# A change to a kernel

A Trainium2 kernel in raw Bass. Each change is traced through the code before it is run; then its result is given, and at the end why.

## The inputs

From the reference program:

~~~python
kernel_name = 'mk_prb_d4_jaxref_r4_b03d82'
~~~

The reference program's inputs, by name, type and shape:

~~~text
L0_attn_x: float32 [8, 512, 256]
L0_attn_time_decay: float32 [256]
L0_attn_time_first: float32 [256]
L0_attn_time_shift: float32 [1, 1, 256]
L0_attn_Wk: float32 [256, 256]
L0_attn_Wv: float32 [256, 256]
L0_attn_Wr: float32 [256, 256]
L0_attn_Wck: float32 [256, 1024]
L0_attn_Wcv: float32 [1024, 256]
L0_attn_Wcr: float32 [256, 256]
L0_attn_ln1_g: float32 [256]
L0_attn_ln1_b: float32 [256]
L0_attn_ln2_g: float32 [256]
L0_attn_ln2_b: float32 [256]
L0_ffn_input_ids: int32 [2, 128]
L0_ffn_gate_w: float32 [16, 256]
L0_ffn_gate_b: float32 [16]
L0_ffn_w13: float32 [16, 256, 256]
L0_ffn_w2: float32 [16, 256, 128]
L0_ffn_w13_s: float32 [256, 256]
L0_ffn_w2_s: float32 [256, 128]
L1_attn_Wq: float32 [256, 256]
L1_attn_Wk: float32 [256, 256]
L1_attn_Wv: float32 [256, 256]
L1_attn_Wo: float32 [256, 256]
L1_attn_gamma: float32 [16]
L1_attn_beta: float32 [16]
L1_ffn_weight: float32 [256, 256]
L1_ffn_alpha: float32 [1]
L1_ffn_bias: float32 [256]
L2_attn_W_qkvf: float32 [1024, 256]
L2_attn_W_conv: float32 [16, 16, 4]
L2_attn_W_proj: float32 [256, 256]
L2_attn_W_ff1: float32 [256, 1024]
L2_attn_W_ff2: float32 [1024, 256]
L2_attn_ln1_g: float32 [256]
L2_attn_ln1_b: float32 [256]
L2_attn_ln2_g: float32 [256]
L2_attn_ln2_b: float32 [256]
L2_ffn_router_w: float32 [8, 256]
L2_ffn_up_proj: float32 [8, 256, 512]
L2_ffn_down_proj: float32 [8, 256, 256]
L3_attn_W_qkv: float32 [256, 768]
L3_attn_b_qkv: float32 [768]
L3_attn_W_vconv: float32 [256, 3]
L3_ffn_gamma1: float32 [256]
L3_ffn_Wq: float32 [256, 256]
L3_ffn_bq: float32 [256]
L3_ffn_Wdown: float32 [256, 64]
L3_ffn_bdown: float32 [64]
L3_ffn_Wup: float32 [64, 512]
L3_ffn_bup: float32 [512]
L3_ffn_Wo: float32 [256, 256]
L3_ffn_bo: float32 [256]
L3_ffn_gamma2: float32 [256]
L3_ffn_Wg: float32 [256, 8]
L3_ffn_bg: float32 [8]
L3_ffn_We: float32 [8, 256, 256]
~~~

## The kernel

This version passes the check below. Parts that the changes do not touch are left out, as marked.

~~~python
from contextlib import ExitStack
import concourse.bass as bass
from concourse import mybir
F32 = mybir.dt.float32
ALU = mybir.AluOpType
ACT = mybir.ActivationFunctionType
AX = mybir.AxisListType
P = 128
B, T, D = 8, 512, 256
KD = D // P
TT = T // P
NT = B * TT
LN_EPS = 1e-5
ONE = 1
DMA = 16
class Room:
    def __init__(self, nc, stack, phase):
        self.nc, self.stack, self.phase = nc, stack, phase
        self.sems = []
        stack.callback(self.clear)
    def block(self):
        nc = self.nc
        for n, sem in enumerate(self.sems):
# ... lines 24 to 32 left out
    def sb(self, name, *shape):
        return self.stack.enter_context(self.nc.sbuf_tensor(f"{self.phase}_{name}", [P, *shape], F32))
    def ps(self, name, *shape):
        return self.stack.enter_context(self.nc.psum_tensor(f"{self.phase}_{name}", [P, *shape], F32))
    def sem(self, name):
        self.sems.append(self.stack.enter_context(self.nc.semaphore(f"{self.phase}_{name}")))
        return self.sems[-1]
# ... lines 40 to 46 left out
    def __init__(self, nc, room, name, keep, eps=None):
        self.nc, self.neg_half = nc, keep.neg_half
        self.eps = keep.eps if eps is None else eps
        self.always = keep.always
        self.stats = room.sb(f"{name}_stats", TT, 6)
        self.moments = room.sb(f"{name}_moments", TT, 2)
        self.var_eps = room.sb(f"{name}_var_eps", TT)
        self.rstd = room.sb(f"{name}_rstd", TT)
        self.stats_done = room.sem(f"{name}_stats_done")
        self.moments_done = room.sem(f"{name}_moments_done")
        self.eps_added = room.sem(f"{name}_eps_added")
        self.rstd_done = room.sem(f"{name}_rstd_done")
# ... lines 59 to 80 left out
    def __init__(self, room, name, banks):
        self.ps = room.ps(name, banks, T)
        self.is_filled = [room.sem(f"{name}_filled{n}") for n in range(banks)]
        self.is_freed = [room.sem(f"{name}_freed{n}") for n in range(banks)]
        self.place = {}
    def take(self, *work):
        use, n = divmod(len(self.place), len(self.is_filled))
        self.place[work] = n, use
# ... lines 89 to 105 left out
RATIO_MAX = 1e24
WAVES0 = ((0, 3), (3, B))
WAVE_TILES = tuple((end - first) * TT * TOP0 + EXPERTS0 - 1 for first, end in WAVES0)
LIST_AT = (0, -(-WAVE_TILES[0] // 4) * 4)
TILES0 = LIST_AT[1] + WAVE_TILES[1]
MOST_TILES = max(WAVE_TILES)
HIDE = -3e38
class Routing:
    def __init__(self, nc, room, keep, wave):
        self.nc, self.keep, self.wave = nc, keep, wave
        first, end = WAVES0[wave]
        self.tiles = slice(TT * first, TT * end)
        self.c = c = TT * (end - first)
        self.work = [room.sb(f"work{n}", c * EXPERTS0) for n in range(2)]
        self.picked = [room.sb(f"picked{n}", c, EXPERTS0) for n in range(TOP0)]
        self.either = room.sb("either", c, EXPERTS0)
        self.more = room.sb("more", EXPERTS0, c)
        self.best = room.sb("best", c)
        self.used = room.sb("used", 3, EXPERTS0)
        self.past = room.sb("past", -(-WAVE_TILES[wave] // 2), EXPERTS0)
        self.expert_of = room.sb("expert_of", MOST_TILES + 1)
        self.slot = room.sb("slot", TOP0, c)
        self.share = room.sb("share", TOP0, c)
        self.share_sum = room.sb("share_sum", c)
        self.step, self.counted = room.sem("route_step"), room.sem("counted")
        self.counts_read, self.slots_ready = room.sem("counts_read"), room.sem("slots_ready")
        self.experts_ready, self.weighed = room.sem("experts_ready"), room.sem("weighed")
        at = 0
        self.table = {}
        for name, size in (("rank", EXPERTS0), ("threshold", NT), ("tile", MOST_TILES),
                           ("again0", EXPERTS0 * TT * WAVES0[0][1]), ("again1", EXPERTS0 * TT * (B - WAVES0[1][0]))):
            self.table[name] = keep.counting[:, at:at + size]
            at += size
# ... lines 139 to 143 left out
        nc, step, c = self.nc, self.step, self.c
# ... lines 145 to 187 left out
    def vector_place(self, dve, between):
        nc, keep, step, c, used = self.nc, self.keep, self.step, self.c, self.used
        totals = self.work[0][:].rearrange("p (e t) -> p e t", e=EXPERTS0)
        over = self.work[1][:].rearrange("p (e t) -> p e t", e=EXPERTS0)
        place = self.work[1][:].rearrange("p (t e) -> p t e", e=EXPERTS0)
# ... lines 193 to 225 left out
        for n in range(TOP0):
            dve.wait_ge(step, ONE + 35 + 2 * n)
            nc.vector.tensor_tensor(self.either[:], self.picked[n][:], place, ALU.mult).then_inc(step, 1)
# ... lines 229 to 233 left out
        nc.vector.tensor_copy(keep.slot_int[:, :, self.tiles], self.slot[:]).then_inc(self.slots_ready, 1)
        between()
        half = -(-WAVE_TILES[self.wave] // 2)
        for n in range(2):
# ... lines 238 to 240 left out
            nc.vector.tensor_tensor(self.past[:, 0:m, :], self.by_expert(used[:, 1, :], m),
                                    self.table["tile"][:, half * n:half * n + m].rearrange("p (j a) -> p j a", a=1)
                                    .broadcast_to([P, m, EXPERTS0]), ALU.is_le).then_inc(step, 1)
# ... lines 244 to 249 left out
        end = WAVE_TILES[self.wave]
# ... lines 251 to 254 left out
        at = LIST_AT[self.wave]
        nc.vector.tensor_copy(keep.expert_int[:, at:at + end], self.expert_of[:, 0:end]).then_inc(self.experts_ready, 1)
        between()
    def vector_weigh(self, dve, between):
        nc, step, c = self.nc, self.weighed, self.c
        dve.wait_ge(self.step, ONE + 43)
        for n in range(TOP0):
# ... lines 262 to 267 left out
            nc.vector.tensor_reduce(self.share[:, n, :], self.either[:], AX.X, ALU.add).then_inc(step, 1)
            between()
        dve.wait_ge(step, ONE + 8)
        nc.vector.tensor_reduce(self.share_sum[:], self.share[:].rearrange("p n t -> p t n"), AX.X, ALU.add).then_inc(step, 1)
        between()
        dve.wait_ge(step, ONE + 9)
        nc.vector.reciprocal(self.share_sum[:], self.share_sum[:]).then_inc(step, 1)
        between()
        dve.wait_ge(step, ONE + 10)
        nc.vector.scalar_tensor_tensor(
            out=self.keep.gate0[:, :, self.tiles], in0=self.share[:], scalar=ROUTE_SCALE,
            in1=self.share_sum[:].rearrange("p (a t) -> p a t", a=1).broadcast_to([P, TOP0, c]),
# ... lines 280 to 285 stand in the diff
        room = Room(nc, stack, "p0")
        ident, x_res, rows, scan = keep.ident, keep.x_res, keep.rows0, keep.scan
        w_kvr = room.sb("w_kvr", KD, 3 * D)
        w_gate = room.sb("w_gate", KD, EXPERTS0)
        gate_b = room.sb("gate_b", EXPERTS0)
        w13s = room.sb("w13s", KD, 2 * INTER0)
        w2s = room.sb("w2s", D)
# ... lines 293 to 301 stand in the diff
        hidden = room.sb("hidden", T)
        ps_x = room.ps("ps_x", KD, T)
        ps_h = room.ps("ps_h", KD, T)
        ps_k = room.ps("ps_k", KD, T)
        ps_v = room.ps("ps_v", KD, T)
# ... lines 307 to 309 left out
        weights_in, cols_in, x_in = room.sem("weights_in"), room.sem("cols_in"), room.sem("x_in")
        xn_saved, v_saved, r_saved = room.sem("xn_saved"), room.sem("v_saved"), room.sem("r_saved")
        setup_done = room.sem("setup_done")
        xn_ready, hn_ready = room.sem("xn_ready"), room.sem("hn_ready")
        xn_turned, hn_turned = room.sem("xn_turned"), room.sem("hn_turned")
        xnT_ready, hT_ready = room.sem("xnT_ready"), room.sem("hT_ready")
        projected = room.sem("projected")
        k_out, v_out, r_out = room.sem("k_out"), room.sem("v_out"), room.sem("r_out")
        gated, scores_ready, biased_ready = room.sem("gated"), room.sem("scores_ready"), room.sem("biased_ready")
        tables_in = room.sem("tables_in")
# ... lines 320 to 328 stand in the diff
        def nothing():
# ... lines 330 to 337 stand in the diff
            for dst, src in ((w_kvr[:], io.l0_w_kvr),
                             (w_gate[:], io.l0_w_gate), (gate_b[:], io.l0_gate_b), (w13s[:], io.l0_w13s),
                             (w2s[:], io.l0_w2s)):
# ... lines 341 to 377 stand in the diff
                dve.wait_ge(scores_ready, ONE + i + 1)
                nc.vector.tensor_tensor(keep.biased[:, batch(i), :], keep.scores[:, batch(i), :],
                                        gate_b[:].rearrange("p (a e) -> p a e", a=1).broadcast_to([P, TT, EXPERTS0]),
# ... lines 381 to 394 stand in the diff
                    norms(i + 1)
# ... lines 396 to 398 left out
                if i == WAVE_END - 1:
                    dve.wait_ge(tables_in, ONE + 2 * DMA)
                    dve.wait_ge(setup_done, ONE + 5)
# ... lines 402 to 407 left out
        def _(pool):
            def scatter(first, last):
                for t in range(first, last):
                    for n in range(TOP0):
                        nc.gpsimd.indirect_dma_start(
                            io.sorted0_scratch, bass.IndirectOffsetOnAxis(ap=keep.slot_int[:, n, t:t + 1], axis=0),
                            rows[:, t, :], None).then_inc(keep.scattered0[0], DMA)
# ... lines 415 to 425 left out
        def _(act):
            act.wait_ge(keep.always, 1)
            def clear_list(n):
                first, last = (0, LIST_AT[1], TILES0)[n:n + 2]
                act.dma_start(io.sorted0_scratch[P * first:P * last].rearrange("(a p) d -> p a d", p=P),
                              keep.zero[:].rearrange("p (a d) -> p a d", a=1).broadcast_to([P, last - first, D])
                              ).then_inc(keep.zeroed0[n], DMA)
            act.wait_ge(cols_in, ONE + DMA)
            act.wait_ge(setup_done, ONE + 5)
# ... lines 435 to 442 stand in the diff
                act.wait_ge(up_done, ONE + i)
                nc.scalar.copy(xnT[:], ps_x[:]).then_inc(xnT_ready, 1)
# ... lines 445 to 456 stand in the diff
                                     ACT.Sigmoid).then_inc(scores_ready, 1)
                act.wait_ge(up_done, ONE + i + 1)
                act.wait_ge(hidden_ready, ONE + i)
# ... lines 460 to 469 stand in the diff
            for i in range(1, B):
# ... lines 471 to 477 left out
        def _(pe):
            pe.wait_ge(weights_in, ONE + 5 * DMA)
            pe.wait_ge(setup_done, ONE + 5)
            def turn_rows(i):
                pe.wait_ge(xn_ready, ONE + i + 1)
# ... lines 483 to 485 left out
                for k in range(KD):
                    for t in range(TT):
                        last = nc.tensor.transpose(ps_x[:, k, t * P:(t + 1) * P], rows[:, TT * i + t, k * P:(k + 1) * P], ident[:])
                last.then_inc(xn_turned, 1)
                pe.wait_ge(hn_ready, ONE + i + 1)
                pe.wait_ge(r_out, ONE + i)
                for k in range(KD):
                    for t in range(TT):
                        last = nc.tensor.transpose(ps_h[:, k, t * P:(t + 1) * P], hn[:, t, k * P:(k + 1) * P], ident[:])
                last.then_inc(hn_turned, 1)
            def products(i):
                pe.wait_ge(hT_ready, ONE + i + 1)
                pe.wait_ge(silu_ready, ONE + i)
                pe.wait_ge(hidden_ready, ONE + i)
                for n, ps in enumerate((ps_k, ps_v, ps_h)):
                    if n == 1:
# ... lines 502 to 509 stand in the diff
                    for k in range(KD):
# ... lines 511 to 513 left out
                pe.wait_ge(k_out, ONE + i + 1)
                for m in range(2):
                    for k in range(KD):
                        last = nc.tensor.matmul(ps_k[:, m, :], w13s[:, k, m * INTER0:(m + 1) * INTER0], xnT[:, k, :],
                                                start=(k == 0), stop=(k == KD - 1))
                last.then_inc(up_done, 1)
            def shared_down(i):
                pe.wait_ge(hidden_ready, ONE + i + 1)
                pe.wait_ge(v_out, ONE + i + 1)
# ... lines 523 to 535 left out
                    routing.tensor_count(pe, totals, upto)
            shared_down(B - 1)
# ... lines 538 to 544 stand in the diff
    with ExitStack() as stack:
        room = Room(nc, stack, "p1")
        ident, scan = keep.ident, keep.scan
        w_expert = room.sb("w_expert", EXPERTS0, 2 * 2 * INTER0 + D)
        sorted_in = [room.sb(f"sorted_in{n}", PER_LOAD0, D) for n in range(2)]
        sortedT = [room.sb(f"sortedT{n}", KD, P) for n in range(2)]
        silu_g = [room.sb(f"silu_g{n}", INTER0) for n in range(2)]
# ... lines 552 to 559 stand in the diff
        expert_in = room.sem("expert_in")
# ... lines 561 to 567 stand in the diff
        @block.tensor
        def _(pe):
# ... lines 570 to 612 left out
        def _(sp):
# ... lines 614 to 616 left out
            for g in range(LOADS0 + 2):
# ... lines 618 to 626 left out
                if g >= 2:
                    done = tiles0_of(g - 2)
                    sp.wait_ge(*side.when_freed("down", done[-1]))
                    at, n = P * done[0], len(done)
# ... lines 631 to 635 left out
        def _(pool):
            pool.wait_ge(routing.slots_ready, ONE + 1)
            pool.wait_ge(keep.zeroed0[1], DMA)
            for t in range(TT * WAVES0[1][0], NT):
                for n in range(TOP0):
                    nc.gpsimd.indirect_dma_start(
                        io.sorted0_scratch, bass.IndirectOffsetOnAxis(ap=keep.slot_int[:, n, t:t + 1], axis=0),
# ... lines 643 to 678 stand in the diff
                h = half_step()
                if h in due:
                    hide(next(tiles))
                return h
            routing.vector_pick(dve, half_step)
            for _ in range(6):
                half_step()
# ... lines 686 to 688 left out
            while pace() is not None:
                pass
            for j in tiles:
                hide(j)
        @block.scalar
        def _(act):
# ... lines 695 to 705 left out
            def hidden_columns(j):
# ... lines 707 to 709 left out
                nc.scalar.copy(hiddenT[j % 2][:], side.bank("hidden", j)[:, 0:P]).then_inc(side.freed("hidden", j), 1)
            def y_rows(j):
# ... lines 712 to 715 left out
                nc.scalar.copy(y_out[g % 2][:, j % PER_LOAD0, :], side.bank("down", j)[:, 0:D]).then_inc(side.freed("down", j), 1)
# ... lines 717 to 725 left out
def layer0_mix(nc, io, keep):
    FF = 4 * D
    NF = FF // P
    with ExitStack() as stack:
        room = Room(nc, stack, "p2")
        ident, x_res, rows, scan = keep.ident, keep.x_res, keep.rows0, keep.scan
# ... lines 732 to 734 left out
        cols = room.sb("cols", KD, 4)
        bonus = room.sb("bonus", KD)
        ones = room.sb("ones", 1)
        v_sb = room.sb("v_sb", KD, T)
        r_sb = room.sb("r_sb", KD, T)
# ... lines 740 to 747 left out
        hT = room.sb("hT", KD, T + 1)
# ... lines 749 to 752 left out
        weights_in, cols_in, setup_done = room.sem("weights_in"), room.sem("cols_in"), room.sem("setup_done")
# ... lines 754 to 763 left out
        def own_rows(i, n, t):
            return TT * TOP0 * (i % 2) + TT * n + t
# ... lines 766 to 834 left out
        def _(sp):
            def load_batch(i):
                sp.wait_ge(y_ready, ONE + i)
                sp.dma_start(v_sb[:], io.v_scratch[i]).then_inc(v_in, DMA)
                sp.dma_start(r_sb[:], io.r_scratch[i]).then_inc(r_in, DMA)
            def load_rows(i):
                sp.wait_ge(x1_ready, ONE + 2 * i)
                sp.dma_start(xn[:], io.xn_scratch[i]).then_inc(xn_in, DMA)
            sp.dma_start(cols[:], io.l0_cols2).then_inc(cols_in, DMA)
# ... lines 844 to 854 left out
        def _(pool):
# ... lines 856 to 871 left out
            def gather(i):
                if i >= 2:
                    pool.wait_ge(combined, ONE + i - 1)
                for n in range(TOP0):
# ... lines 876 to 882 stand in the diff
            read_q(1)
# ... lines 884 to 891 left out
        def _(dve):
            dve.wait_ge(cols_in, ONE + DMA)
            nc.vector.tensor_copy(hT[:, :, 0:1], cols[:, :, 2:3]).then_inc(setup_done, 1)
            nc.vector.memset(total[:, :, 0:1], 0.0).then_inc(setup_done, 1)
            nc.vector.memset(ones[:], 1.0).then_inc(setup_done, 1)
            def values(i):
                dve.wait_ge(q_read, ONE + i + 1)
                dve.wait_ge(v_in, ONE + DMA * (i + 1))
                nc.vector.reciprocal(inv[:], inv[:]).then_inc(chain, 1)
# ... lines 901 to 904 left out
                nc.vector.reciprocal(den[:], den[:]).then_inc(chain, 1)
# ... lines 906 to 922 left out
                nc.vector.tensor_tensor(y[:], y[:], r_sb[:], ALU.mult).then_inc(y_ready, 1)
# ... lines 924 to 935 left out
            def measure(i):
# ... lines 937 to 939 left out
                xb = x_res[:, TT * i:TT * (i + 1), :]
                nc.vector.tensor_tensor(xb, xb, x1[:], ALU.add).then_inc(x1_added, 1)
            def finish(i):
                for half in range(2):
                    dve.wait_ge(rr_ready, ONE + 2 * i + half + 1)
                    dve.wait_ge(*side.when_filled("kv", i, half))
                    nc.vector.tensor_tensor(halves(rr, half), side.bank("kv", i, half), halves(rr, half),
# ... lines 947 to 950 left out
                xb = x_res[:, TT * i:TT * (i + 1), :]
                nc.vector.tensor_tensor(xb, xb, rr[:], ALU.add).then_inc(batch_done, 1)
            def combine(i):
                dve.wait_ge(batch_done, ONE + i + 1)
                dve.wait_ge(gathered[i], DMA * TOP0 * TT)
                for n in range(TOP0):
                    if n:
                        dve.wait_ge(part_combined, ONE + (TOP0 - 1) * i + n)
# ... lines 959 to 965 stand in the diff
            values(0)
            new_rows(0)
# ... lines 968 to 983 left out
        def _(act):
            act.wait_ge(cols_in, ONE + DMA)
            nc.scalar.activation(bonus[:], cols[:, :, 3], ACT.Exp).then_inc(setup_done, 1)
            act.wait_ge(setup_done, ONE + 4)
            def rows_normalised(i):
# ... lines 989 to 992 left out
                for t in range(TT):
                    last = nc.scalar.activation(hn[:, t, :], x1[:, t, :], ACT.Identity, bias=neg_mean[:, 1, t:t + 1],
                                                scale=ln.rstd[:, t:t + 1])
                last.then_inc(hn_ready, 1)
            def columns(i):
# ... lines 998 to 1000 left out
                for k in range(KD):
                    act.wait_ge(*side.when_filled("hn", i, k))
                    nc.scalar.activation(hT[:, k, 1:T + 1], side.bank("hn", i, k), ACT.Identity, bias=cols[:, k, 1:2],
                                         scale=cols[:, k, 0:1]).then_inc(side.freed("hn", i, k), 1)
# ... lines 1005 to 1037 left out
HEADS, HD = 16, 16
PER_BLOCK = P // HD
SLOT = 32
# ... lines 1041 to 1047 left out
def layer1(nc, io, keep):
    with ExitStack() as stack:
        room = Room(nc, stack, "a1")
        ident, x_res = keep.ident, keep.x_res
# ... lines 1052 to 1055 left out
        bias = room.sb("bias", D)
# ... lines 1057 to 1079 left out
        v_sb = [room.sb(f"v_sb{n}", TT, HEADS, SLOT) for n in range(2)]
# ... lines 1081 to 1091 left out
        xn_ready, bias_added = room.sem("xn_ready"), room.sem("bias_added")
# ... lines 1093 to 1560 left out
NEG = -1e30
# ... lines 1562 to 1566 left out
        room = Room(nc, stack, "a2")
        ident, x_res = keep.ident, keep.x_res
# ... lines 1569 to 1571 left out
        cols = room.sb("cols", KD, 2)
# ... lines 1573 to 1576 left out
        hT = [room.sb(f"hT{n}", KD, T) for n in range(2)]
# ... lines 1578 to 1583 left out
        v_sb = room.sb("v_sb", TT, HEADS, SLOT)
# ... lines 1585 to 1605 left out
        xn_ready, xn_saved, hn_ready = room.sem("xn_ready"), room.sem("xn_saved"), room.sem("hn_ready")
# ... lines 1607 to 2265 left out
        room = Room(nc, stack, "b2")
        ident, x_res = keep.ident, keep.x_res
# ... lines 2268 to 2271 left out
        cols = room.sb("cols", KD, 2)
# ... lines 2273 to 2275 left out
        rows = room.sb("rows", NT, D)
# ... lines 2277 to 2279 left out
        hT = room.sb("hT", KD, T)
# ... lines 2281 to 2296 left out
        slot_int = stack.enter_context(nc.sbuf_tensor("b2_slot_int", [P, 2, NT], mybir.dt.int32))
# ... lines 2298 to 2593 left out
            def place():
                dve.wait_ge(*side.when_filled("count"))
                totals = side.bank("count")[:, 0:NE].rearrange("p (t e) -> p t e", e=EXPERTS2)
                upto = side.bank("count")[:, NE:2 * NE].rearrange("p (t e) -> p t e", e=EXPERTS2)
                nc.vector.tensor_copy(running[:], totals.rearrange("p t e -> p e t")).then_inc(route_step, 1)
                dve.wait_ge(route_step, ONE + 17)
                flat = running[:].rearrange("p e t -> p (e t)")
                nc.vector.tensor_tensor_scan(more[:].rearrange("p e t -> p (e t)"), counting[:, AGAIN], flat, 0.0,
                                             ALU.mult, ALU.add).then_inc(route_step, 1)
                dve.wait_ge(route_step, ONE + 18)
                full = more[:, :, NT - 1:NT].broadcast_to([P, EXPERTS2, NT])
                limits = counting[:, THRESHOLD].rearrange("p (a n) -> p a n", a=1).broadcast_to([P, EXPERTS2, NT])
                nc.vector.tensor_tensor(running[:], full, limits, ALU.is_gt).then_inc(route_step, 1)
                dve.wait_ge(route_step, ONE + 19)
                nc.vector.tensor_reduce(used[:, 0, :], running[:], AX.X, ALU.add).then_inc(route_step, 1)
                dve.wait_ge(route_step, ONE + 20)
                nc.vector.tensor_tensor_scan(used[:, 1, :], ones[:, 0:EXPERTS2], used[:, 0, :], 0.0,
                                             ALU.mult, ALU.add).then_inc(route_step, 1)
                dve.wait_ge(route_step, ONE + 21)
                nc.vector.tensor_tensor(used[:, 2, :], used[:, 1, :], used[:, 0, :], ALU.subtract).then_inc(route_step, 1)
                dve.wait_ge(route_step, ONE + 22)
                nc.vector.tensor_scalar(used[:, 2, :], used[:, 2, :], float(P), -1.0, ALU.mult, ALU.add).then_inc(route_step, 1)
                nc.vector.tensor_tensor(work[0][:], more[:].rearrange("p e t -> p t e"), totals, ALU.subtract).then_inc(route_step, 1)
                dve.wait_ge(route_step, ONE + 24)
                nc.vector.tensor_tensor(work[0][:], work[0][:], upto, ALU.add).then_inc(side.freed("count"), 1)
                dve.wait_ge(*side.when_freed("count"))
                nc.vector.tensor_tensor(work[0][:], work[0][:], by_expert(used[:, 2, :], NT), ALU.add).then_inc(route_step, 1)
                dve.wait_ge(route_step, ONE + 25)
                for n in range(2):
                    done = nc.vector.tensor_tensor(picked[n][:], picked[n][:], work[0][:], ALU.mult)
                done.then_inc(route_step, 1)
                dve.wait_ge(route_step, ONE + 26)
                for n in range(2):
                    done = nc.vector.tensor_reduce(slot[:, n, :], picked[n][:], AX.X, ALU.add)
                done.then_inc(route_step, 1)
                dve.wait_ge(route_step, ONE + 27)
                nc.vector.tensor_copy(slot_int[:], slot[:]).then_inc(slots_ready, 1)
                nc.vector.tensor_tensor(past[:], by_expert(used[:, 1, :], TILES2),
                                        counting[:, TILE].rearrange("p (j a) -> p j a", a=1).broadcast_to([P, TILES2, EXPERTS2]),
                                        ALU.is_le).then_inc(route_step, 1)
                dve.wait_ge(route_step, ONE + 28)
                nc.vector.tensor_reduce(expert_of[:], past[:], AX.X, ALU.add).then_inc(route_step, 1)
                dve.wait_ge(route_step, ONE + 29)
                nc.vector.tensor_scalar(expert_of[:], expert_of[:], float(EXPERTS2 - 1), None, ALU.min).then_inc(route_step, 1)
                dve.wait_ge(route_step, ONE + 30)
                nc.vector.tensor_copy(expert_int[:], expert_of[:]).then_inc(experts_ready, 1)
# ... lines 2640 to 2789 left out
def layer3(nc, io, keep):
    with ExitStack() as stack:
        room = Room(nc, stack, "c3")
        ident, x_res = keep.ident, keep.x_res
# ... lines 2794 to 2800 left out
        rows = room.sb("rows", 2 * D + EXPERTS3)
        cols = room.sb("cols", KD, 6)
# ... lines 2803 to 2855 left out
        shift_step, shift_ready, xn_ready = room.sem("shift_step"), room.sem("shift_ready"), room.sem("xn_ready")
# ... lines 2857 to 2874 left out
        TILES = PAIRS * TT
# ... lines 2876 to 2878 left out
        LAST = B - 1
# ... lines 2880 to 2888 left out
        def batch(i):
            return slice(TT * i, TT * (i + 1))
# ... lines 2891 to 3497 left out
        def _(act):
# ... lines 3499 to 3701 left out
            def h2_columns_half(half):
# ... lines 3703 to 3705 left out
                for m in range(KD):
                    last = nc.scalar.activation(h2T[:, m, 2 * half * P:(2 * half + 2) * P],
                                                side.bank("h2_half", half)[:, 2 * m * P:2 * (m + 1) * P], ACT.Copy,
                                                scale=gains[:, m, 1:2])
                last.then_inc(side.freed("h2_half", half), 1)
            def gates_half(half):
# ... lines 3712 to 3714 left out
                for t in (2 * half, 2 * half + 1):
                    last = nc.scalar.activation(gate_exp[:, t, :], neg_gate[:, t, :], ACT.Exp, bias=gate_min[:, t:t + 1],
                                                scale=-1.0, accum_out=gate_sum[:, t:t + 1])
# ... lines 3718 to 3739 left out
def build_program(nc, io):
    with ExitStack() as stack:
        keep = Names()
        room = Room(nc, stack, "all")
        keep.ident = room.sb("ident", P)
        keep.neg_half = room.sb("neg_half", 2 * P)
        keep.eps = room.sb("eps", TT)
        keep.always = room.sem("always")
        keep.zero, keep.zeroed = room.sb("zero", D), room.sem("zeroed")
        keep.scattered0 = [room.sem(f"scattered0_{n}") for n in range(2)]
        keep.scattered2 = room.sem("scattered2")
        keep.gathered0 = [room.sem(f"gathered0_{n}") for n in range(B)]
        keep.gathered2 = [room.sem(f"gathered2_{n}") for n in range(B)]
        keep.x_res = room.sb("x_res", NT, D)
        load_constants(nc, io, keep)
        with ExitStack() as layer0:
# ... lines 3756 to 3761 stand in the diff
            keep.gate0 = room0.sb("gate0", TOP0, NT)
            keep.counting = room0.sb("counting", EXPERTS0 + NT + MOST_TILES + EXPERTS0 * NT)
            keep.causal, keep.ones = room0.sb("causal", P), room0.sb("ones", P)
            keep.zeroed0 = [room0.sem(f"zeroed{n}") for n in range(2)]
# ... lines 3766 to 3773 left out
        room = Room(nc, stack, "constants")
# ... lines 3775 to 3788 left out
def kernel(**a):
# ... lines 3790 to 3797 left out
    def columns(*rows):
# ... lines 3799 to 3877 left out
    shapes.update(sorted_scratch=(TILES2 * P, D), y_scratch=(TILES2 * P, D),
                  sorted0_scratch=(TILES0 * P, D), y0_scratch=(TILES0 * P, D))
    dram.update({name: nc.dram_tensor(name, shape, F32).ap() for name, shape in shapes.items()})
    io = namedtuple("Dram", dram)(**dram)
# ... lines 3882 to 3884 left out
~~~

## The check

Each version is built for the chip and then run in the instruction-level simulator with its race detector on. The run must end, and the outputs must be finite and agree with the reference within bounds. A version can fail by a data race, a semaphore race, a deadlock, NaN or inf, wrong values, a read of memory that it has not written, or a refusal by the build. The simulator fills memory that was never written with NaN and refuses most reads of bytes that still belong to an earlier tile.

## Change 1, to the kernel above

~~~diff
--- before.py
+++ after.py
@@ -280,6 +280,41 @@
             op0=ALU.mult, op1=ALU.mult).then_inc(step, 1)
         between()
 CLEAR_BEHIND = (1, 5)
+TOGETHER = 2
+CHUNK = T // TOGETHER
+CHUNK_TILES = CHUNK // P
+SETS = B // TOGETHER
+EARLY_FROM, EARLY = SETS, ((4, 4, 6, 10, 12),) * 3 + ((0, 0, 6, 10, 0),)
+EARLY_HALVES = sum(sum(pieces) for pieces in EARLY)
+def sorted_tile(i, t):
+    group = SETS * (t // CHUNK_TILES) + i // TOGETHER
+    return TT * group + CHUNK_TILES * (i % TOGETHER) + t % CHUNK_TILES
+class Recurrence:
+    def __init__(self, nc, keep, step, first, end):
+        self.nc, self.keep, self.step, self.first = nc, keep, step, first // 2
+        self.halves = iter(range(first, end))
+    def grow(self, dve, t):
+        nc, scan, share, new = self.nc, self.keep.scan, self.keep.share, self.keep.new
+        if t > self.first:
+            dve.wait_ge(self.step, ONE + 5 * (t - self.first))
+        nc.vector.scalar_tensor_tensor(out=new[:, 0, :], in0=scan[:, t, :], scalar=1.0, in1=scan[:, t + 1, :],
+                                       op0=ALU.add, op1=ALU.mult).then_inc(self.step, 1)
+        nc.vector.scalar_tensor_tensor(out=new[:, 1, :], in0=share[:, 0, :], scalar=1.0, in1=share[:, 1, :],
+                                       op0=ALU.min, op1=ALU.add).then_inc(self.step, 1)
+    def settle(self, dve, t):
+        nc, scan, share, new = self.nc, self.keep.scan, self.keep.share, self.keep.new
+        dve.wait_ge(self.step, ONE + 5 * (t - self.first) + 2)
+        nc.vector.reciprocal(share[:, 0, :], new[:, 0, :]).then_inc(self.step, 1)
+        nc.vector.scalar_tensor_tensor(out=share[:, 1, :], in0=new[:, 0, :], scalar=1.0, in1=new[:, 1, :],
+                                       op0=ALU.min, op1=ALU.mult).then_inc(self.step, 1)
+        nc.vector.scalar_tensor_tensor(
+            out=scan[:, t + 1, :], in0=new[:, 0, :],
+            scalar=RATIO_MAX, in1=new[:, 1, :], op0=ALU.min, op1=ALU.mult).then_inc(self.step, 1)
+    def half_step(self, dve):
+        h = next(self.halves, None)
+        if h is not None:
+            (self.settle if h % 2 else self.grow)(dve, h // 2)
+        return h
 def layer0_project(nc, io, keep):
     WAVE_END = WAVES0[0][1]
     with ExitStack() as stack:
@@ -293,9 +328,11 @@
         cols = room.sb("cols", KD, 4)
         hn = room.sb("hn", TT, D)
         xnT = room.sb("xnT", KD, T)
-        hT = room.sb("hT", KD, T + 1)
-        k_sb = room.sb("k_sb", KD, T + 1)
-        dk = room.sb("dk", KD, T)
+        hT = room.sb("hT", KD, TOGETHER, CHUNK + 1)
+        h_edge = [room.sb(f"h_edge{n}", KD, B) for n in range(2)]
+        k_sb = room.sb("k_sb", KD * TOGETHER, CHUNK + 2)
+        k_edge = [room.sb(f"k_edge{n}", KD, B) for n in range(2)]
+        dk = room.sb("dk", KD * TOGETHER, CHUNK + 1)
         v_sb = room.sb("v_sb", KD, T)
         r_sb = room.sb("r_sb", KD, T)
         silu_g = room.sb("silu_g", T)
@@ -320,9 +357,21 @@
         dk_ready, decayed = room.sem("dk_ready"), room.sem("decayed")
         up_done, silu_ready = room.sem("up_done"), room.sem("silu_ready")
         hidden_ready, down_done, shared_added = room.sem("hidden_ready"), room.sem("down_done"), room.sem("shared_added")
+        step, share_set = room.sem("step"), room.sem("share_set")
+        recurrence = Recurrence(nc, keep, step, 0, EARLY_HALVES)
+        assert EARLY_HALVES % 2 == 0 and EARLY_HALVES // 2 < CHUNK
         block = room.block()
-        def x_tiles(i, t):
-            return x_res[:, TT * i + t, :]
+        def place(g):
+            return divmod(g, SETS)
+        def members(g):
+            first = TOGETHER * (g % SETS)
+            return slice(first, first + TOGETHER)
+        def times(g):
+            first = CHUNK_TILES * (g // SETS)
+            return slice(first, first + CHUNK_TILES)
+        def x_tiles(g, n):
+            chunk, which = place(g)
+            return x_res[:, TT * (TOGETHER * which + n // CHUNK_TILES) + CHUNK_TILES * chunk + n % CHUNK_TILES, :]
         def batch(i):
             return slice(TT * i, TT * (i + 1))
         totals, upto = ps_x[:, 0, 0:routing.c * EXPERTS0], ps_x[:, 1, 0:routing.c * EXPERTS0]
@@ -330,8 +379,11 @@
             pass
         @block.sync
         def _(sp):
-            def load_x(i):
-                sp.dma_start(x_res[:, batch(i), :], io.x[i]).then_inc(x_in, DMA)
+            def load_x(g):
+                chunk, which = place(g)
+                for i in range(members(g).start, members(g).stop):
+                    at = TT * i + CHUNK_TILES * chunk
+                    sp.dma_start(x_res[:, at:at + CHUNK_TILES, :], io.x[i][:, times(g), :]).then_inc(x_in, DMA)
             load_x(0)
             sp.dma_start(cols[:], io.l0_cols).then_inc(cols_in, DMA)
             n = 0
@@ -341,37 +393,54 @@
                 sp.dma_start(dst, src).then_inc(weights_in, DMA)
                 n += 1
             assert n == 5
-            def save(i):
-                sp.wait_ge(xn_ready, ONE + i + 1)
-                sp.dma_start(io.xn_scratch[i], rows[:, batch(i), :]).then_inc(xn_saved, DMA)
-                sp.wait_ge(v_out, ONE + i + 1)
-                sp.dma_start(io.v_scratch[i], v_sb[:]).then_inc(v_saved, DMA)
-                sp.wait_ge(r_out, ONE + i + 1)
-                sp.dma_start(io.r_scratch[i], r_sb[:]).then_inc(r_saved, DMA)
+            def save(g):
+                chunk, which = place(g)
+                columns = slice(CHUNK * chunk, CHUNK * (chunk + 1))
+                sp.wait_ge(xn_ready, ONE + g + 1)
+                for j in range(TOGETHER):
+                    at = TT * g + CHUNK_TILES * j
+                    sp.dma_start(io.xn_scratch[TOGETHER * which + j][:, times(g), :], rows[:, at:at + CHUNK_TILES, :]
+                                 ).then_inc(xn_saved, DMA)
+                sp.wait_ge(v_out, ONE + g + 1)
+                for j in range(TOGETHER):
+                    sp.dma_start(io.v_scratch[TOGETHER * which + j][:, :, columns], v_sb[:, :, j * CHUNK:(j + 1) * CHUNK]
+                                 ).then_inc(v_saved, DMA)
+                sp.wait_ge(r_out, ONE + g + 1)
+                for j in range(TOGETHER):
+                    sp.dma_start(io.r_scratch[TOGETHER * which + j][:, :, columns], r_sb[:, :, j * CHUNK:(j + 1) * CHUNK]
+                                 ).then_inc(r_saved, DMA)
             for i in range(B):
                 if i + 1 < B:
-                    sp.wait_ge(x_in, ONE + DMA * (i + 1))
+                    sp.wait_ge(x_in, ONE + DMA * TOGETHER * (i + 1))
                     load_x(i + 1)
                 if i == 1:
                     sp.dma_start(keep.counting[:], io.l0_counting).then_inc(tables_in, DMA)
                     sp.dma_start(keep.causal[:], io.causal).then_inc(tables_in, DMA)
                 save(i)
             for done in (xn_saved, v_saved, r_saved):
-                sp.wait_ge(done, ONE + DMA * B)
+                sp.wait_ge(done, ONE + DMA * TOGETHER * B)
         @block.vector
         def _(dve):
-            nc.vector.memset(k_sb[:, :, T:T + 1], 0.0).then_inc(setup_done, 1)
+            nc.vector.memset(k_sb[:], 0.0).then_inc(setup_done, 1)
             nc.vector.memset(keep.ones[:], 1.0).then_inc(setup_done, 1)
             nc.vector.memset(keep.expert_int[:], 0).then_inc(setup_done, 1)
             dve.wait_ge(cols_in, ONE + DMA)
-            nc.vector.tensor_copy(hT[:, :, 0:1], cols[:, :, 2:3]).then_inc(setup_done, 1)
+            nc.vector.tensor_copy(hT[:, :, :, 0], cols[:, :, 2:3].broadcast_to([P, KD, TOGETHER])).then_inc(setup_done, 1)
             nc.vector.memset(scan[:, 0, :], 0.0).then_inc(setup_done, 1)
+            nc.vector.memset(keep.share[:, 0, :], 1.0).then_inc(share_set, 1)
+            nc.vector.memset(keep.share[:, 1, :], 0.0).then_inc(share_set, 1)
+            def steps(i, piece):
+                if i >= EARLY_FROM:
+                    for _ in range(EARLY[i - EARLY_FROM][piece]):
+                        recurrence.half_step(dve)
             def norms(i):
-                dve.wait_ge(x_in, ONE + DMA * (i + 1))
+                dve.wait_ge(x_in, ONE + DMA * TOGETHER * (i + 1))
                 ln_a.vector_moments(dve, lambda t: x_tiles(i, t), i)
+                steps(i - 1, 0)
                 ln_a.vector_apply(dve, lambda t: x_tiles(i, t), lambda t: rows[:, TT * i + t, :], i).then_inc(xn_ready, 1)
                 dve.wait_ge(xn_ready, ONE + i + 1)
                 ln_b.vector_moments(dve, lambda t: rows[:, TT * i + t, :], i)
+                steps(i - 1, 1)
                 dve.wait_ge(hn_turned, ONE + i)
                 ln_b.vector_apply(dve, lambda t: rows[:, TT * i + t, :], lambda t: hn[:, t, :], i).then_inc(hn_ready, 1)
             def rest(i):
@@ -381,14 +450,21 @@
                                         ALU.add).then_inc(biased_ready, 1)
                 dve.wait_ge(k_out, ONE + i + 1)
                 dve.wait_ge(decayed, ONE + i)
-                nc.vector.tensor_tensor(dk[:], k_sb[:, :, 0:T], k_sb[:, :, 1:T + 1],
+                nc.vector.tensor_tensor(dk[:], k_sb[:, :, 0:CHUNK + 1], k_sb[:, :, 1:CHUNK + 2],
                                         ALU.subtract).then_inc(dk_ready, 1)
+                if i == EARLY_FROM:
+                    dve.wait_ge(decayed, ONE + SETS)
+                    dve.wait_ge(share_set, ONE + 2)
+                steps(i, 2)
                 dve.wait_ge(silu_ready, ONE + i + 1)
                 dve.wait_ge(down_done, ONE + i)
                 nc.vector.tensor_tensor(hidden[:], silu_g[:], ps_k[:, 1, :], ALU.mult).then_inc(hidden_ready, 1)
+                steps(i, 3)
                 dve.wait_ge(down_done, ONE + i + 1)
-                xb = x_res[:, batch(i), :].rearrange("p a d -> p (a d)")
-                nc.vector.tensor_tensor(xb, xb, ps_v[:].rearrange("p a d -> p (a d)"), ALU.add).then_inc(shared_added, 1)
+                xb = x_res[:].rearrange("p (b t) d -> p b (t d)", t=TT)[:, members(i), times(i).start * D:times(i).stop * D]
+                nc.vector.tensor_tensor(xb, xb, ps_v[:].rearrange("p a d -> p (a d)").rearrange("p (j x) -> p j x", j=TOGETHER),
+                                        ALU.add).then_inc(shared_added, 1)
+                steps(i, 4)
             norms(0)
             for i in range(B):
                 if i + 1 < B:
@@ -435,8 +511,16 @@
             def rows_turned(i):
                 act.wait_ge(hn_turned, ONE + i + 1)
                 act.wait_ge(projected, ONE + 3 * i)
+                chunk, which = place(i)
+                if chunk:
+                    act.wait_ge(hT_ready, ONE + i - SETS + 1)
+                    nc.scalar.copy(hT[:, :, :, 0], h_edge[(chunk - 1) % 2][:, :, members(i)])
                 for k in range(KD):
-                    last = nc.scalar.activation(hT[:, k, 1:T + 1], ps_h[:, k, :], ACT.Identity,
+                    turned = ps_h[:, k, :].rearrange("p (j c) -> p j c", j=TOGETHER)
+                    if chunk + 1 < TOGETHER:
+                        nc.scalar.activation(h_edge[chunk % 2][:, k, members(i)], turned[:, :, CHUNK - 1], ACT.Identity,
+                                             bias=cols[:, k, 1:2], scale=cols[:, k, 0:1])
+                    last = nc.scalar.activation(hT[:, k, :, 1:CHUNK + 1], turned, ACT.Identity,
                                                 bias=cols[:, k, 1:2], scale=cols[:, k, 0:1])
                 last.then_inc(hT_ready, 1)
                 act.wait_ge(xn_turned, ONE + i + 1)
@@ -445,12 +529,19 @@
             def results(i):
                 act.wait_ge(projected, ONE + 3 * i + 1)
                 act.wait_ge(dk_ready, ONE + i)
-                nc.scalar.copy(k_sb[:, :, 0:T], ps_k[:]).then_inc(k_out, 1)
+                chunk, which = place(i)
+                if chunk:
+                    act.wait_ge(k_out, ONE + i - SETS + 1)
+                    nc.scalar.copy(k_sb[:, :, 0].rearrange("p (k j) -> p k j", k=KD), k_edge[(chunk - 1) % 2][:, :, members(i)])
+                if chunk + 1 < TOGETHER:
+                    nc.scalar.copy(k_edge[chunk % 2][:, :, members(i)],
+                                   ps_k[:].rearrange("p k (j c) -> p k j c", j=TOGETHER)[:, :, :, CHUNK - 1])
+                nc.scalar.copy(k_sb[:, :, 1:CHUNK + 1], ps_k[:].rearrange("p k (j c) -> p (k j) c", j=TOGETHER)).then_inc(k_out, 1)
                 act.wait_ge(projected, ONE + 3 * i + 2)
-                act.wait_ge(v_saved, ONE + DMA * i)
+                act.wait_ge(v_saved, ONE + DMA * TOGETHER * i)
                 nc.scalar.copy(v_sb[:], ps_v[:]).then_inc(v_out, 1)
                 act.wait_ge(projected, ONE + 3 * i + 3)
-                act.wait_ge(r_saved, ONE + DMA * i)
+                act.wait_ge(r_saved, ONE + DMA * TOGETHER * i)
                 nc.scalar.activation(r_sb[:], ps_h[:], ACT.Sigmoid).then_inc(r_out, 1)
                 act.wait_ge(gated, ONE + i + 1)
                 nc.scalar.activation(keep.scores[:, batch(i), :], ps_x[:, 0, 0:TT * EXPERTS0].rearrange("p (t e) -> p t e", t=TT),
@@ -460,10 +551,13 @@
                 nc.scalar.activation(silu_g[:], ps_k[:, 0, :], ACT.Silu).then_inc(silu_ready, 1)
             def decays(i):
                 act.wait_ge(dk_ready, ONE + i + 1)
+                chunk, which = place(i)
+                first, end = (0 if chunk else 1), (CHUNK if chunk + 1 < TOGETHER else CHUNK + 1)
                 for k in range(KD):
-                    last = nc.scalar.activation(
-                        scan[:, 1:T + 1, B * k + i], dk[:, k, :],
-                        ACT.Exp, bias=cols[:, k, 3:4])
+                    out = scan[:, CHUNK * chunk + first:CHUNK * chunk + end, B * k + members(i).start:B * k + members(i).stop]
+                    last = nc.scalar.activation(out.rearrange("p t b -> p b t"),
+                                                dk[:, TOGETHER * k:TOGETHER * (k + 1), first:end],
+                                                ACT.Exp, bias=cols[:, k, 3:4])
                 last.then_inc(decayed, 1)
             rows_turned(0)
             results(0)
@@ -502,8 +596,8 @@
                         pe.wait_ge(shared_added, ONE + i)
                     for m in range(KD):
                         for k in range(KD):
-                            last = nc.tensor.matmul(ps[:, m, :], w_kvr[:, k, n * D + m * P:n * D + (m + 1) * P],
-                                                    hT[:, k, 0:T], start=(k == 0), stop=(k == KD - 1))
+                            last = nc.tensor.matmul(ps[:, m, :].rearrange("p (j c) -> p j c", j=TOGETHER), w_kvr[:, k, n * D + m * P:n * D + (m + 1) * P],
+                                                    hT[:, k, :, 0:CHUNK], start=(k == 0), stop=(k == KD - 1))
                     last.then_inc(projected, 1)
                 pe.wait_ge(xnT_ready, ONE + i + 1)
                 for t in range(TT):
@@ -538,7 +632,7 @@
 PER_LOAD0 = 4
 LOADS0 = -(-TILES0 // PER_LOAD0)
 FIRST_LIST_LOADS = LIST_AT[1] // PER_LOAD0
-HIDE_FROM, HIDE_EVERY = 80, (117, 20)
+HIDE_FROM, HIDE_EVERY = EARLY_HALVES + 80, (101, 20)
 def tiles0_of(load):
     return range(PER_LOAD0 * load, min(PER_LOAD0 * (load + 1), TILES0))
 def layer0_experts(nc, io, keep):
@@ -552,8 +646,6 @@
         hidden = [room.sb(f"hidden{n}", INTER0) for n in range(2)]
         hiddenT = [room.sb(f"hiddenT{n}", P) for n in range(2)]
         y_out = [room.sb(f"y_out{n}", PER_LOAD0, D) for n in range(2)]
-        new = room.sb("new", 2, KD * B)
-        share = room.sb("bounded", 2, KD * B)
         ps_totals, ps_upto = room.ps("ps_totals", T), room.ps("ps_upto", T)
         side = Ring(room, "side", 6)
         routing = Routing(nc, room, keep, 1)
@@ -561,7 +653,8 @@
         sorted_landed = [room.sem(f"sorted_landed{n}") for n in range(2)]
         y_stored = [room.sem(f"y_stored{n}") for n in range(2)]
         silu_ready = room.sem("silu_ready")
-        step, share_set = room.sem("step"), room.sem("share_set")
+        step = room.sem("step")
+        recurrence = Recurrence(nc, keep, step, EARLY_HALVES, 2 * T)
         block = room.block()
         totals, upto = (ps[:, 0:routing.c * EXPERTS0] for ps in (ps_totals, ps_upto))
         UP = 2 * INTER0
@@ -643,36 +736,15 @@
                         keep.rows0[:, t, :], None).then_inc(keep.scattered0[1], DMA)
         @block.vector
         def _(dve):
-            nc.vector.memset(share[:, 0, :], 1.0).then_inc(share_set, 1)
-            nc.vector.memset(share[:, 1, :], 0.0).then_inc(share_set, 1)
-            dve.wait_ge(share_set, ONE + 2)
-            def grow(t):
-                if t:
-                    dve.wait_ge(step, ONE + 5 * t)
-                nc.vector.scalar_tensor_tensor(out=new[:, 0, :], in0=scan[:, t, :], scalar=1.0, in1=scan[:, t + 1, :],
-                                               op0=ALU.add, op1=ALU.mult).then_inc(step, 1)
-                nc.vector.scalar_tensor_tensor(out=new[:, 1, :], in0=share[:, 0, :], scalar=1.0, in1=share[:, 1, :],
-                                               op0=ALU.min, op1=ALU.add).then_inc(step, 1)
-            def settle(t):
-                dve.wait_ge(step, ONE + 5 * t + 2)
-                nc.vector.reciprocal(share[:, 0, :], new[:, 0, :]).then_inc(step, 1)
-                nc.vector.scalar_tensor_tensor(out=share[:, 1, :], in0=new[:, 0, :], scalar=1.0, in1=new[:, 1, :],
-                                               op0=ALU.min, op1=ALU.mult).then_inc(step, 1)
-                nc.vector.scalar_tensor_tensor(
-                    out=scan[:, t + 1, :], in0=new[:, 0, :],
-                    scalar=RATIO_MAX, in1=new[:, 1, :], op0=ALU.min, op1=ALU.mult).then_inc(step, 1)
             def hide(j):
                 dve.wait_ge(silu_ready, ONE + j + 1)
                 if j >= 2:
                     dve.wait_ge(*side.when_filled("hidden", j - 2))
                 nc.vector.tensor_tensor(hidden[j % 2][:], silu_g[j % 2][:], side.bank("up", j)[:, INTER0:UP],
                                         ALU.mult).then_inc(side.freed("up", j), 1)
-            halves, tiles = iter(range(2 * T)), iter(range(TILES0))
+            tiles = iter(range(TILES0))
             def half_step():
-                h = next(halves, None)
-                if h is not None:
-                    (settle if h % 2 else grow)(h // 2)
-                return h
+                return recurrence.half_step(dve)
             due = {HIDE_FROM + HIDE_EVERY[0] * j // HIDE_EVERY[1] for j in range(TILES0)}
             assert len(due) == TILES0
             def pace():
@@ -876,7 +948,7 @@
                     for t in range(TT):
                         nc.gpsimd.indirect_dma_start(
                             rows[:, own_rows(i, n, t), :], None, io.y0_scratch,
-                            bass.IndirectOffsetOnAxis(ap=keep.slot_int[:, n, TT * i + t:TT * i + t + 1], axis=0)
+                            bass.IndirectOffsetOnAxis(ap=keep.slot_int[:, n, sorted_tile(i, t):sorted_tile(i, t) + 1], axis=0)
                             ).then_inc(gathered[i], DMA)
             pool.wait_ge(setup_done, ONE + 4)
             read_q(0)
@@ -959,7 +1031,7 @@
                     for t in range(TT):
                         tile = TT * i + t
                         last = nc.vector.scalar_tensor_tensor(
-                            out=x_res[:, tile, :], in0=rows[:, own_rows(i, n, t), :], scalar=keep.gate0[:, n, tile:tile + 1],
+                            out=x_res[:, tile, :], in0=rows[:, own_rows(i, n, t), :], scalar=keep.gate0[:, n, sorted_tile(i, t):sorted_tile(i, t) + 1],
                             in1=x_res[:, tile, :], op0=ALU.mult, op1=ALU.add)
                     last.then_inc(part_combined if n < TOP0 - 1 else combined, 1)
             dve.wait_ge(setup_done, ONE + 4)
@@ -3756,6 +3828,7 @@
             room0 = Room(nc, layer0, "k0")
             keep.scan = room0.sb("scan", T + 1, KD * B)
             keep.rows0 = room0.sb("rows0", NT, D)
+            keep.share, keep.new = room0.sb("share", 2, KD * B), room0.sb("new", 2, KD * B)
             keep.scores, keep.biased = room0.sb("scores", NT, EXPERTS0), room0.sb("biased", NT, EXPERTS0)
             keep.slot_int = layer0.enter_context(nc.sbuf_tensor("k0_slot_int", [P, TOP0, NT], mybir.dt.int32))
             keep.expert_int = layer0.enter_context(nc.sbuf_tensor("k0_expert_int", [P, TILES0], mybir.dt.int32))
~~~

### Trace

1. Hunks in diff order.
- Constants (TOGETHER=2, CHUNK=256, CHUNK_TILES=2, SETS=4, EARLY), `sorted_tile`, class `Recurrence` on `scan`, `share`, `new`, `step`.
- Phase p0 buffers: `hT`, `h_edge`, `k_sb`, `k_edge`, `dk` reshaped or new.
- Semaphores `step`, `share_set`; helpers `place`, `members`, `times`, `x_tiles`.
- Vector: setup memsets, `steps` inside `norms` and `rest`, new `dk`, new `xb`.
- Scalar: `rows_turned`, `results`, `decays` by chunk.
- Tensor: matmul views on `ps` and `hT`.
- p1: `new`, `share` and recurrence moved out; HIDE_FROM.
- p2: slot and gate index by `sorted_tile`; build_program: `keep.share`, `keep.new`.

2. Group arithmetic. g=0 gives chunk 0, batches 0 and 1; g=5 gives chunk 1, batches 2 and 3; g=7 gives chunk 1, batches 6 and 7. Rows tile 4g+n holds batch 2*(g%4)+n//2, time tile 2*chunk+n%2. `sorted_tile(3, 2)`: group 4*1+1=5, tile 20+2+0=22, and g=5, n=2 is batch 3, time tile 2. The two agree, for slots and gates alike.

3. Load counts. Group i needs x_in at ONE+32(i+1). `load_x(i + 1)` is issued only after all earlier 32s arrived, so no later DMA fills an earlier count. The Trainium skill's DMA page says only the full increments mean landed data; here each threshold is full. For v, `act.wait_ge(v_saved, ONE + DMA * TOGETHER * i)` precedes copy i, and save i follows v_out i. Closed; r_saved is alike.

4. Keys. `k_sb` is [128,4,258], memset to 0. Column 1+c holds time 256*chunk+c, so dk[d] is k at 256*chunk+d-1 minus the next one, which belongs in scan index 256*chunk+d. Chunk 0 writes scan 1..255 from dk 1..255; chunk 1 writes 256..512 from dk 0..256. dk[0] uses k_edge (time 255), and dk[256] uses the zero in column 257. All of scan 1..512 is covered once.

5. Do the edge copies have writers and waits? Group 4 reads `k_edge[0]` for batches 0 and 1, written by group 0, after `act.wait_ge(k_out, ONE + i - SETS + 1)` = ONE+1. The k_out increment is on an instruction later in the strict FIFO of ScalarE. Column 0 is overwritten after dk_ready ONE+4, so DVE has finished reading. `h_edge` follows the same shape through hT_ready, and hT column 0 is overwritten after projected ONE+12. Group 0 uses column 0 from the setup copy, the fourth of five setup increments. Closed.

6. Operands. The matmul output [128,2,256] is 512 fp32, one bank, and the moving view has the same shape. `p (k j) c` merges because 512 = 2*256. `xb` is [128,2,512] against ps_v viewed [128,2,512], in tile order. These are accepted shapes.

7. p1 handoff. EARLY_HALVES = 36*3+16 = 124, so p0 does t=0..61 and p1 starts at t=62 with `first`=62, waits counted from a fresh `step`. grow(62) reads scan 62 and `share` from the earlier phase. Both now live in `keep`.

8. When do the early steps start? The vector loop prints `norms(0)`, then `for i in range(B):`, `if i + 1 < B:`, `norms(i + 1)`. Nothing stands between the loop head and that call, so `rest(i)` comes after it. The order is therefore norms(4), rest(3), norms(5), rest(4).

9. norms(5) contains `steps(i - 1, 0)` = steps(4, 0). Since 4 >= EARLY_FROM, EARLY[0][0]=4 half steps run: grow(0), settle(0), grow(1), settle(1). Then steps(4, 1) runs four more, t=2 and 3, before the hn_turned wait. The wait meant to guard them, `dve.wait_ge(decayed, ONE + SETS)`, sits in rest(4), before steps(4, 2), hence after these eight half steps.

10. What do they touch? grow(0) reads scan[:,0,:] and scan[:,1,:], all 16 columns. Columns 6, 7, 14 and 15 of scan[:,1,:] are written by decays(3), whose members are batches 6 and 7. Settle(0) then writes scan[:,1,:] as well. The question is whether DVE has observed decays(3).

11. Waits on DVE up to that point. rest(3) waits `decayed, ONE + i` = ONE+3, covering decays 0..2 only. It then waits silu_ready ONE+4, from the silu closing results(3). decays(3) waits dk_ready ONE+4, issued by rest(3) after k_out of group 3, and is a separate call after results(3) on ScalarE, so silu does not cover it. down_done ONE+4 comes from the tensor queue after hidden_ready and v_out; shared_down(3) must precede products(4)'s ps_v work, since that waits shared_added ONE+4, so it cannot need hT of group 4.

12. Does norms(5) itself help? x_in ONE+32*6 follows load_x(5), issued after save(3), which waits xn_ready, v_out and r_out of group 3; r_out(3) is in results(3), before decays(3). The waits inside `vector_moments` are left out, and no printed line links them to decays. So no printed chain orders decays(3) before grow(0).

13. Is `share` exposed too? The memsets are on DVE and share_set is waited only in rest(4), but DVE has since waited on many later results of its own in-order queue, xn_ready among them. That suspicion closes; it does not help with scan, written by ScalarE.

14. Later trips: rest(4) waits decayed ONE+4, so steps from piece 2 onwards are ordered, and chunk 1's decays write 256..512 while early steps touch at most scan 62. Those are disjoint.

15. Weighing. Layout, indices, counts and shapes hold. The weak place is the eight half steps in norms(5), which read and rewrite scan 1..4 with only decays 0..2 known complete. In practice ScalarE may well finish decays(3) earlier, so values could be right, but the race detector should object to scan being unordered between ScalarE and VectorE. The forecast is a data race; the left-out norm lines are the remaining doubt.

Verdict before the run: it fails with a data race (chance of passing: 24 in 100).

### Result

The version failed with a data race.

~~~text
RaceCondition: Single-core race (core 0)
READ(k0_scan) without proper synchronization with prior op WRITE(k0_scan) which is Activation instruction #56, but this READ is only synchronized with Activation instructions through #51.
Prior Instruction I-1507 : ACT Activation wait:S[p0_dk_ready]>=5 out=[dt.float32@k0_scan_set+22:[[8208, 128], [1, 2], [16, 255]]] in=[dt.float32@p0_dk_set+1:[[1028, 128], [257, 2], [1, 255]], dt.float32@p0_cols_set+3:[[8, 128], [1, 1]], 1, 0] func=ActivationFunctionType.Exp 
Current Instruction I-611 : DVE TensorScalarPtr out=[dt.float32@k0_new_set:[[32, 128], [1, 16]]] in=[dt.float32@k0_scan_set:[[8208, 128], [1, 16]], 1, dt.float32@k0_scan_set+16:[[8208, 128], [1, 16]]] op0=AluOpType.add reverse0=False op1=AluOpType.mult reverse1=False apply_transpose=False is_tensor_scalar_addr=False is_scalar_tensor_tensor=True is_tensor_tensor_scan=False negate_second_output=False  update:S[p0_step]++1
~~~

## Trying a fix

Steps 9 and 10 found it: I-611 is `grow(0)` in `norms(5)`, reading k0_scan; I-1507, Activation #56 waiting for p0_dk_ready, is `decays(3)`, beyond #51. The guard in `rest(4)` comes too late, so both its waits must precede `steps(i - 1, 0)`.

~~~diff
--- before.py
+++ after.py
@@ -437,4 +437,7 @@
                 dve.wait_ge(x_in, ONE + DMA * TOGETHER * (i + 1))
                 ln_a.vector_moments(dve, lambda t: x_tiles(i, t), i)
+                if i - 1 == EARLY_FROM:
+                    dve.wait_ge(decayed, ONE + SETS)
+                    dve.wait_ge(share_set, ONE + 2)
                 steps(i - 1, 0)
                 ln_a.vector_apply(dve, lambda t: x_tiles(i, t), lambda t: rows[:, TT * i + t, :], i).then_inc(xn_ready, 1)
@@ -453,7 +456,4 @@
                 nc.vector.tensor_tensor(dk[:], k_sb[:, :, 0:CHUNK + 1], k_sb[:, :, 1:CHUNK + 2],
                                         ALU.subtract).then_inc(dk_ready, 1)
-                if i == EARLY_FROM:
-                    dve.wait_ge(decayed, ONE + SETS)
-                    dve.wait_ge(share_set, ONE + 2)
                 steps(i, 2)
                 dve.wait_ge(silu_ready, ONE + i + 1)
~~~

The first recurrence step now follows decays 0 to 3, which fill scan 1 to 255 for every batch, and both `share` memsets. Later decays write scan 256 to 512, beyond step 61. The new risk is a deadlock, but `decays(3)` needs dk_ready from `rest(3)`, already issued, and the preceding turn of group 4 needs only `norms(4)`. The left-out ScalarE and norm lines remain a small doubt, as does a second hidden fault. Chance of passing: 88 in 100.

The patched version passed the check.

The run confirms the moved guard and shows no deadlock; the patched version was not run on a chip. It cures the fault and keeps all 124 early half steps, giving up the overlap of `decays(3)` with the rest of `norms(5)`. "both its waits must precede" is too strong: `xn_ready` waits already cover the earlier `share` memsets, and no run tested `share_set` alone. "the preceding turn of group 4" guesses at left-out ScalarE lines, and "needs only `norms(4)`" is false as written: `rows_turned(4)` also waits for `projected` and `up_done`, which TensorE raises for group 3.

## Why change 1 failed

The deciding rule, that a read of another engine's write must be properly synchronized with it, comes from the message. Before the change the whole recurrence ran in p1, in a later block than `decays`, so no step could meet an unfinished one.

The Trainium skill's architecture overview calls unsynchronised concurrent access a real hazard, so a chip could read unfinished decay factors, and `settle(0)` also writes index 1; not run there.

The trace in hindsight. The forecast was right. Steps 8 to 11 decided it, and they hold.

Step 12 rested partly on the left-out lines of `vector_moments`; the message settles that doubt, since nothing there ordered DVE after the write of `decays(3)`. The passing run supports the layout, count and shape findings of steps 2 to 7, and the hand-over at t=62, all of which the patched version leaves unchanged. The doubt of step 13 about `share` is not tested: the first run stopped at the `scan` read, and in the patched version every early step follows the `share_set` wait.

To carry over. When work on a buffer is moved earlier into a software-pipelined loop, list the calls in issue order and check that each moved piece, including any placed in the next iteration's prologue, follows a wait, direct or through a chain, that covers the other engine's writes to the bytes the piece uses.
